# A change to a kernel

A Trainium2 kernel in Tile for eight cores. Each change is traced through the code before it is run; then its result is given, and at the end why.

## The inputs

From the reference program:

~~~python
kernel_name = 'mk_prb_d1_jaxref_r8_7519e2'
~~~

The reference program's inputs, by name, type and shape, before any split over the cores:

~~~text
L0_attn_x: bfloat16 [4, 1024, 128]
L0_attn_rby: bfloat16 [3]
L0_attn_Wq: bfloat16 [128, 128]
L0_attn_bq: bfloat16 [128]
L0_attn_Wk: bfloat16 [128, 128]
L0_attn_bk: bfloat16 [128]
L0_attn_Wv: bfloat16 [128, 128]
L0_attn_bv: bfloat16 [128]
L0_attn_Wo: bfloat16 [128, 128]
L0_attn_bo: bfloat16 [128]
L0_attn_ln_gamma: bfloat16 [128]
L0_attn_ln_beta: bfloat16 [128]
L0_ffn_gate_w: bfloat16 [128, 8]
L0_ffn_gate_b: bfloat16 [8]
L0_ffn_w1: bfloat16 [8, 128, 512]
L0_ffn_b1: bfloat16 [8, 512]
L0_ffn_w2: bfloat16 [8, 512, 128]
L0_ffn_b2: bfloat16 [8, 128]
~~~

## The kernel

This version passes the check below. Lines that stand in the diff are not repeated here, as marked.

~~~python
import math
from contextlib import ExitStack
import ml_dtypes
import numpy as np
import concourse.bass as bass
from concourse import mybir
from concourse.kernels.custom_comms.mesh import tile_mesh_allgather_device
F32 = mybir.dt.float32
BF16 = mybir.dt.bfloat16
I32 = mybir.dt.int32
U32 = mybir.dt.uint32
ALU = mybir.AluOpType
ACT = mybir.ActivationFunctionType
AX = mybir.AxisListType
EG = mybir.EngineType
SHIFT = 35.0
MEAN_LIMIT = 30.0
SPREAD_LIMIT = 85.0
EPS = 1e-5
# ... lines 20 to 25 stand in the diff
    nc = tc.nc
    out = outs[0]
    v, s, g, pe_, sy = nc.vector, nc.scalar, nc.gpsimd, nc.tensor, nc.sync
    x = ins["L0_attn_x"]
    with ExitStack() as ctx:
        P1 = ctx.enter_context(tc.sbuf_pool(name="p1", bufs=1))
        WK = ctx.enter_context(tc.sbuf_pool(name="wk", bufs=2))
        PT = ctx.enter_context(tc.sbuf_pool(name="pt", bufs=4))
        HT = ctx.enter_context(tc.sbuf_pool(name="ht", bufs=3))
        SL = ctx.enter_context(tc.sbuf_pool(name="slow", bufs=1))
        psS = ctx.enter_context(tc.psum_pool(name="psS", bufs=2))
        psA = ctx.enter_context(tc.psum_pool(name="psA", bufs=1))
        psF = ctx.enter_context(tc.psum_pool(name="psF", bufs=3))
        def sb(shape, dt, name):
            return P1.tile(shape, dt, name=name)
        def fbank(shape=(128, 512), dt=F32):
            return psF.tile(list(shape), dt, name="f", tag="f")
        p_idx = np.arange(128)
        cst = np.zeros((128, 10), dtype=np.float32)
        cst[:, 0] = 10000.0 ** (-2.0 * (2 * (p_idx // 2)) / 128.0) / (2.0 * math.pi)
        cst[:, 1] = 768.0 + 0.25 * (p_idx % 2)
        for i in range(8):
            cst[:, 2 + i] = ((p_idx // 8) % 8 == i)
        mats = np.concatenate([np.eye(128), (p_idx[:, None] // 8 == p_idx[None, :] // 8)], axis=1).astype(ml_dtypes.bfloat16)
        cst_d, mats_d = nc.inline_tensor(cst, name="cst"), nc.inline_tensor(mats, name="mats")
        own = nc.partition_id() % 2
        oth = 1 - own
        xt = sb([128, 2, 4, 128], BF16, "xt")
        xtf = xt[:].rearrange("p h j d -> p (h j d)")
        rby = sb([128, 3], BF16, "rby")
        ct = sb([128, 10], F32, "ct")
        cm = sb([128, 2, 128], BF16, "cm")
        wall = sb([128, 4, 128], BF16, "wall")
        colb = sb([128, 4], BF16, "colb")
        w1 = sb([128, 8, 512], BF16, "w1")
        w2 = sb([128, 8, 4, 128], BF16, "w2")
        b1 = sb([128, 8, 4], BF16, "b1")
        gw = sb([128, 8], BF16, "gw")
        gbias = sb([128, 8], BF16, "gbias")
        gb = sb([128, 2, 128], BF16, "gb")
        b2 = sb([128, 128], BF16, "b2")
        pos = sb([128, 512], F32, "pos")
        V = sb([128, 8, 16, 9], BF16, "V")
        ones = sb([128, 128], BF16, "ones")
        io8 = sb([128, 8], F32, "io8")
        mpad = sb([128, 4, 128], BF16, "mpad")
        sc = sb([128, 8], F32, "sc")
        warm = sb([128, 2], F32, "warm")
        u = sb([128, 2, 512], F32, "u")
        ph = sb([128, 2, 512], I32, "ph")
        offs = sb([128, 2], F32, "offs")
        peT = sb([128, 1024], BF16, "peT")
        xn = sb([128, 2, 4, 128], BF16, "xn")
        rstd = sb([128, 8], F32, "rstd")
        nmr = sb([128, 8], F32, "nmr")
        mv = sb([128, 8, 2], F32, "mv")
        wT = sb([128, 4, 128], BF16, "wT")
        cols = sb([128, 4], F32, "cols")
        sbq = sb([128, 1], F32, "sbq")
        sm0 = sb([128, 1], F32, "sm0")
        hT = sb([128, 1024], BF16, "hT")
        KT = sb([128, 1024], BF16, "KT")
        QT = sb([128, 512], BF16, "QT")
        QP = sb([128, 8, 512], BF16, "QP")
        xnTo = sb([128, 512], BF16, "xnTo")
        hbT = sb([128, 512], BF16, "hbT")
        acc = sb([128, 4, 128], F32, "acc")
        mask = sb([128, 4, 8], F32, "mask")
        maskT = sb([128, 512], BF16, "maskT")
        flagi = sb([128, 1], I32, "flagi")
        O = sb([128, 4, 128], BF16, "O")
        gam = sb([128, 128], F32, "gam")
        idb, bd = cm[:, 0], cm[:, 1]
        hm = ct[:, 2:10]
        def rsqrt_ops(dst, var, eps, n, tag):
            a = WK.tile([128, n], F32, name=tag + "a", tag=tag + "a")
            na = WK.tile([128, n], F32, name=tag + "n", tag=tag + "n")
            y = WK.tile([128, n], F32, name=tag + "y", tag=tag + "y")
            t = WK.tile([128, n], F32, name=tag + "t", tag=tag + "t")
            ops = [
                lambda: v.tensor_scalar(a[:], var, eps, None, op0=ALU.add),
                lambda: v.tensor_scalar(na[:], var, eps, -0.5, op0=ALU.add, op1=ALU.mult),
                lambda: v.tensor_scalar(t[:].bitcast(I32), a[:].bitcast(I32), 1, None, op0=ALU.logical_shift_right),
                lambda: v.tensor_scalar(y[:].bitcast(I32), t[:].bitcast(I32), -1.0, float(MAGIC), op0=ALU.mult, op1=ALU.add),
            ]
            for it in range(2):
                ops += [
                    lambda: v.tensor_tensor(t[:], y[:], y[:], op=ALU.mult),
                    lambda: v.tensor_tensor(t[:], t[:], na[:], op=ALU.mult),
                    lambda d=(dst if it == 1 else y[:]): v.scalar_tensor_tensor(d, t[:], 1.5, y[:], op0=ALU.add, op1=ALU.mult),
                ]
            return ops
# ... lines 118 to 229 stand in the diff
            groups += [(ci, i, kb, per) for i in range(8) for kb in range(0, 8, per)]
        NG = len(groups)
        ps_of, pt_of = {}, {}
        def scores(n):
            ci, i, kb, per = groups[n]
            j0, nj = CHUNKS[ci]
            t = ps_of.get(n)
            if t is None:
                t = psS.tile([128, 2, 512], F32, name="sg")
            for k in range(per):
                for hi in range(2):
                    r = slice(hi * 64, hi * 64 + 64)
                    pe_.matmul(t[:, hi, k * nj * 128:(k + 1) * nj * 128], KT[r, (kb + k) * 128:(kb + k + 1) * 128],
# ... lines 243 to 282 stand in the diff
            v.tensor_scalar(kb[:], kb[:], 1.0 / 1024.0, None, op0=ALU.mult)
            dk = sb([128, 1024], BF16, "dk")
            v.tensor_scalar(dk[:], KT[:], kb[:], None, op0=ALU.subtract)
            v.tensor_tensor(dk[:], dk[:], dk[:], op=ALU.mult)
            qq = sb([128, 512], BF16, "qq")
            v.tensor_tensor(qq[:], QT[:], QT[:], op=ALU.mult)
            qk = sb([128, 512], BF16, "qk")
            v.tensor_scalar(qk[:], QT[:], kb[:], None, op0=ALU.mult)
            mx = sb([128, 4], F32, "mx")
            yield
            for i, src in enumerate([dk[:, 0:512], dk[:, 512:1024], qq[:], qk[:]]):
                f = fbank()
                pe_.matmul(f[:], bd, src, start=True, stop=True)
                v.tensor_reduce(out=mx[:, i:i + 1], in_=f[:], op=ALU.max, axis=AX.X, apply_absolute_value=(i == 3))
                yield
            v.tensor_tensor(mx[:, 0:1], mx[:, 0:1], mx[:, 1:2], op=ALU.max)
            v.tensor_tensor(mx[:, 0:1], mx[:, 0:1], mx[:, 2:3], op=ALU.mult)
            v.tensor_scalar(mx[:, 0:1], mx[:, 0:1], SPREAD_LIMIT * SPREAD_LIMIT, None, op0=ALU.is_le)
            v.tensor_scalar(mx[:, 3:4], mx[:, 3:4], MEAN_LIMIT, None, op0=ALU.is_le)
            fl = sb([128, 1], BF16, "fl")
            v.tensor_tensor(fl[:], mx[:, 0:1], mx[:, 3:4], op=ALU.mult)
            f = fbank()
            pe_.matmul(f[:, 0:1], ones[:], fl[:], start=True, stop=True)
            v.tensor_copy(flagi[:], f[:, 0:1])
            yield
        def ffn():
            v.tensor_scalar(hbT[:], hT[:, 0:512], cols[:, 3:4], None, op0=ALU.add)
            v.tensor_scalar(sc[:, 3:4], rby[:, 2:3], 0.1 * math.sin(2.0 * math.pi * 0.5), 1.0, op0=ALU.mult, op1=ALU.add)
            v.tensor_scalar(sc[:, 4:5], rby[:, 1:2], 0.1 * EPS, EPS, op0=ALU.mult, op1=ALU.add)
            v.tensor_scalar(sc[:, 5:6], rby[:, 0:1], 0.1, 1.0, op0=ALU.mult, op1=ALU.add)
            v.scalar_tensor_tensor(sc[:, 5:6], rby[:, 2:3], 0.05, sc[:, 5:6], op0=ALU.mult, op1=ALU.add)
            v.tensor_scalar(gam[:], gb[:, 0], sc[:, 5:6], None, op0=ALU.mult)
            v.tensor_tensor(acc[:], xtf[:, bass.ds(own * 512, 512)].rearrange("p (j d) -> p j d", j=4), gb[:, 1:2, :].to_broadcast([128, 4, 128]), op=ALU.add)
            yield
            lg = sb([128, 4, 8], F32, "lg")
            f = fbank()
            for j in range(4):
                pe_.matmul(f[:, j * 8:j * 8 + 8], xnTo[:, j * 128:(j + 1) * 128], gw[:], start=True, stop=True)
            v.tensor_tensor(lg[:], f[:, 0:32].rearrange("p (j e) -> p j e", e=8),
                            gbias[:].unsqueeze(1).to_broadcast([128, 4, 8]), op=ALU.add)
            for j in range(4):
                m8 = WK.tile([128, 8], F32, name="m8")
                i8 = WK.tile([128, 8], U32, name="i8")
                f8 = WK.tile([128, 2], F32, name="f8")
                mk = WK.tile([128, 8], F32, name="mk")
                v.max(m8[:], lg[:, j])
                v.max_index(i8[:], m8[:], lg[:, j])
                v.tensor_copy(f8[:], i8[:, 0:2])
# ... lines 331 to 366 stand in the diff
            s.activation(pt[:, :, 0:w], ps_of[n][:, :, 0:w], ACT.Exp, bias=-SHIFT)
            pt_of[n] = pt
        avs = [None]
        rden = sb([128, 2, 2, 4], F32, "rden")
        def pv(n):
            pt = pt_of[n]
# ... lines 373 to 379 stand in the diff
                    for j in range(nj):
                        c = k * nj * 128 + j * 128
                        pe_.matmul(av[:, i % 2, hi, j], pt[:, hi, c:c + 128], V[:, kb + k, hi * 8 + i],
                                   start=(kb + k == 0 and i % 2 == 0 and hi == 0 and j == 0), stop=(kb + k == 7),
                                   skip_group_check=True)
            if kb + per == 8 and i % 2 == 1:
                v.reciprocal(rden[:, :, :, 0:nj], av[:, :, :, 0:nj, 8])
                for hi in range(2):
                    c = hi * 64 + (i - 1) * 8
                    v.tensor_tensor(O[:, j0:j0 + nj, c:c + 16].rearrange("p j (g d) -> p g j d", d=8),
                                    av[:, :, hi, 0:nj, 0:8], rden[:, :, hi, 0:nj].unsqueeze(3).to_broadcast([128, 2, nj, 8]),
                                    op=ALU.mult)
        ov = out.rearrange("b s d -> (b s) d").rearrange("(r p j) d -> p r j d", r=8, p=128, j=4)
        U = sb([128, 4, 128], F32, "U")
        mv2 = sb([128, 4, 2], F32, "mv2")
        rs2 = sb([128, 4], F32, "rs2")
        OT = sb([128, 4, 128], BF16, "OT")
        def project(ci):
            j0, nj = CHUNKS[ci]
            last = ci == len(CHUNKS) - 1
# ... lines 400 to 408 stand in the diff
                v.bn_aggr(mv2[:, j0 + j], st2[:])
            js = slice(j0, j0 + nj)
            if last:
                s.activation(rs2[:, js], mv2[:, js, 1], ACT.Sqrt, bias=sc[:, 4:5])
            for j in range(nj):
                v.scalar_tensor_tensor(U[:, j0 + j], yp[:, j], mv2[:, j0 + j, 0:1], gam[:], op0=ALU.subtract, op1=ALU.mult)
            if last:
                v.reciprocal(rs2[:, js], rs2[:, js])
            else:
                for op in rsqrt_ops(rs2[:, js], mv2[:, js, 1], sc[:, 4:5], nj, "r2"):
                    op()
        def send(ci):
            j0, nj = CHUNKS[ci]
            mine = sb([128, nj, 128], BF16, "mine%d" % ci)
            every = sb([128, 8, nj, 128], BF16, "every%d" % ci)
            for j in range(nj):
                v.scalar_tensor_tensor(mine[:, j], U[:, j0 + j], rs2[:, j0 + j:j0 + j + 1], acc[:, j0 + j],
                                       op0=ALU.mult, op1=ALU.add)
            tile_mesh_allgather_device(tc, every[:].rearrange("p r j d -> p r (j d)"), mine[:].rearrange("p j d -> p (j d)"),
# ... lines 428 to 433 stand in the diff
            QPf = QP[:].rearrange("p i q -> p (i q)")
            Vf = V[:].rearrange("p k h d -> p k (h d)")
            with tc.For_i(0, 32, 1) as ij:
                i, j = ij // 4, ij % 4
                qs = SL.tile([128, 128], BF16, name="qs")
                v.tensor_copy(qs[:], QPf[:, bass.ds(ij * 128, 128)])
                for hi in range(2):
                    r = slice(hi * 64, hi * 64 + 64)
# ... lines 442 to 475 stand in the diff
            v.memset(V[:, :, :, 0:8], 0.0)
# ... lines 477 to 494 stand in the diff
                pv(n)
                pv(n + 1)
# ... lines 497 to 510 stand in the diff
~~~

## The check

Each version is built for the chip and then run in the instruction-level simulator with its race detector on. The run must end, and the outputs must be finite and agree with the reference within bounds. A version can fail by a data race, a semaphore race, a deadlock, NaN or inf, wrong values, a read of memory that it has not written, or a refusal by the build. The simulator fills memory that was never written with NaN and refuses most reads of bytes that still belong to an earlier tile. Tile gives a tile its slot at its first write; tiles of one tag take their slots in the order in which the code first writes them, while other ready work may be reordered; a deadlock over slots is found when the kernel is built.

## Change 1, to the kernel above

~~~diff
--- before.py
+++ after.py
@@ -20,6 +20,7 @@
 MAGIC = 0x5F3759DF
 CHUNKS = [(0, 3), (3, 1)]
 GUARD_AT = 16
+PROJECT_AT = 68
 def input_shard_spec():
     return {"L0_attn_x": (("core_a", "core_b"), None, None)}
 def kernel(tc, ins, outs):
@@ -118,112 +119,105 @@
         with tc.manual_schedule(engines={EG.PE, EG.Activation, EG.DVE, EG.Pool}):
             xv = x[0].rearrange("(h p j) d -> p h j d", h=2, p=128, j=4)
             with nc.allow_non_contiguous_dma(reason="small bias"):
+                sy.dma_start(out=rby[:], in_=ins["L0_attn_rby"][None, :].to_broadcast([128, 3]))
+                s.dma_start(out=xt[:, 1], in_=xv[:, 1])
                 sy.dma_start(out=xt[:, 0], in_=xv[:, 0])
-                s.dma_start(out=xt[:, 1], in_=xv[:, 1])
-                sy.dma_start(out=rby[:], in_=ins["L0_attn_rby"][None, :].to_broadcast([128, 3]))
                 s.dma_start(out=ct[:], in_=cst_d[:, :])
                 sy.dma_start(out=cm[:].rearrange("p a b -> p (a b)"), in_=mats_d[:, :])
-                for i, n in ((1, "q"), (0, "k")):
+                for i, n in ((1, "q"), (0, "k"), (2, "v"), (3, "o")):
                     sy.dma_start(out=wall[:, i], in_=ins["L0_attn_W" + n][:, :])
-                    sy.dma_start(out=colb[:, 1 - i:2 - i], in_=ins["L0_attn_b" + n][:].unsqueeze(1))
-                for i, n in ((2, "v"), (3, "o")):
-                    sy.dma_start(out=wall[:, i], in_=ins["L0_attn_W" + n][:, :])
-                    sy.dma_start(out=colb[:, i:i + 1], in_=ins["L0_attn_b" + n][:].unsqueeze(1))
+                    k = {"q": 0, "k": 1, "v": 2, "o": 3}[n]
+                    sy.dma_start(out=colb[:, k:k + 1], in_=ins["L0_attn_b" + n][:].unsqueeze(1))
                 for q in range(4):
                     sy.dma_start(out=w1[:, 2 * q:2 * q + 2], in_=ins["L0_ffn_w1"][2 * q:2 * q + 2].rearrange("e h f -> h e f"))
                     sy.dma_start(out=w2[:, 2 * q:2 * q + 2],
                                  in_=ins["L0_ffn_w2"][2 * q:2 * q + 2].rearrange("e (p c) h -> p e c h", c=4))
                 g.iota(pos[:].rearrange("p (j q) -> p j q", j=4), pattern=[[1, 4], [4, 128]], base=0,
                        channel_multiplier=0, allow_small_or_imprecise_dtypes=True)
+                g.dma_start(out=gw[:], in_=ins["L0_ffn_gate_w"][:, :])
+                g.dma_start(out=gbias[:], in_=ins["L0_ffn_gate_b"][None, :].to_broadcast([128, 8]))
+                g.dma_start(out=b1[:], in_=ins["L0_ffn_b1"].rearrange("e (p c) -> p e c", c=4))
+                g.memset(b2[:], 0.0)
+                g.dma_start(out=gb[:, 0], in_=ins["L0_attn_ln_gamma"][None, :].to_broadcast([128, 128]))
+                g.dma_start(out=gb[:, 1], in_=ins["L0_attn_ln_beta"][None, :].to_broadcast([128, 128]))
+                g.dma_start(out=b2[0:8, :], in_=ins["L0_ffn_b2"][:, :])
                 g.memset(V[:, :, :, 8:9], 1.0)
                 pm = 0.1 * math.sin(2.0 * math.pi * 0.25)
                 v.memset(warm[:], 0.0)
                 s.activation(warm[:, 0:1], warm[:, 1:2], ACT.Sin)
-                def stats(dyn, k):
-                    for j in range(4):
-                        st = WK.tile([128, 6], F32, name="st%d" % (k * 4 + j))
-                        yield lambda st=st, j=j: v.bn_stats(st[:], xtf[:, bass.ds(dyn * 512 + j * 128, 128)])
-                        yield lambda st=st, j=j: v.bn_aggr(mv[:, k * 4 + j], st[:])
-                so = list(stats(own, 0))
-                for i in (0, 2, 1, 4, 3, 6, 5, 7):
-                    so[i]()
-                v.tensor_scalar(sc[:, 0:1], rby[:, 2:3], pm, 1.0, op0=ALU.mult, op1=ALU.add)
-                rs_own = rsqrt_ops(rstd[:, 0:4], mv[:, 0:4, 1], EPS, 4, "r10")
-                rs_oth = rsqrt_ops(rstd[:, 4:8], mv[:, 4:8, 1], EPS, 4, "r11")
-                st_o = list(stats(oth, 1))
-                rs_own[0]()
-                v.reciprocal(sc[:, 0:1], sc[:, 0:1])
-                rs_own[1]()
-                rs_own[2]()
-                v.tensor_tensor(sc[:, 0:1], sc[:, 0:1], ct[:, 0:1], op=ALU.mult)
-                rs_own[3]()
-                st_o[0]()
-                v.scalar_tensor_tensor(offs[:, 1:2], sc[:, 0:1], 512.0, ct[:, 1:2], op0=ALU.mult, op1=ALU.add)
-                v.tensor_copy(offs[:, 0:1], ct[:, 1:2])
+                sc_ops = [
+                    lambda: v.tensor_scalar(sc[:, 0:1], rby[:, 2:3], pm, 1.0, op0=ALU.mult, op1=ALU.add),
+                    lambda: v.reciprocal(sc[:, 0:1], sc[:, 0:1]),
+                    lambda: v.tensor_tensor(sc[:, 0:1], sc[:, 0:1], ct[:, 0:1], op=ALU.mult),
+                    lambda: v.scalar_tensor_tensor(offs[:, 1:2], sc[:, 0:1], 512.0, ct[:, 1:2], op0=ALU.mult, op1=ALU.add),
+                    lambda: v.tensor_copy(offs[:, 0:1], ct[:, 1:2]),
+                ]
+                scale_ops = [
+                    lambda: v.tensor_scalar(sc[:, 1:2], rby[:, 0:1], 0.1, 1.0, op0=ALU.mult, op1=ALU.add),
+                    lambda: v.scalar_tensor_tensor(sc[:, 1:2], rby[:, 1:2], 0.05, sc[:, 1:2], op0=ALU.mult, op1=ALU.add),
+                    lambda: v.scalar_tensor_tensor(sc[:, 1:2], rby[:, 2:3], 0.15, sc[:, 1:2], op0=ALU.mult, op1=ALU.add),
+                    lambda: v.tensor_scalar(sc[:, 1:2], sc[:, 1:2], 1.0 / math.sqrt(8.0), None, op0=ALU.mult),
+                    lambda: v.tensor_tensor(sm0[:], hm[:, 0:1], sc[:, 1:2], op=ALU.mult),
+                    lambda: v.tensor_copy(cols[:, 0:2], colb[:, 0:2]),
+                    lambda: v.tensor_tensor(sbq[:], cols[:, 0:1], sc[:, 1:2], op=ALU.mult),
+                ]
+                sts = []
+                for k in range(8):
+                    st = WK.tile([128, 6], F32, name="st%d" % k)
+                    dyn = own if k < 4 else oth
+                    v.bn_stats(st[:], xtf[:, bass.ds(dyn * 512 + (k % 4) * 128, 128)])
+                    sts.append(st)
+                    if k == 0:
+                        sc_ops.pop(0)()
+                    if k >= 1:
+                        v.bn_aggr(mv[:, k - 1], sts[k - 1][:])
+                    if k >= 3 and sc_ops:
+                        sc_ops.pop(0)()
+                v.bn_aggr(mv[:, 7], sts[7][:])
                 s.activation(u[:, 0], pos[:], ACT.Identity, scale=sc[:, 0:1], bias=offs[:, bass.ds(own, 1)])
                 s.activation(u[:, 1], pos[:], ACT.Identity, scale=sc[:, 0:1], bias=offs[:, bass.ds(oth, 1)])
-                rs_own[4]()
-                st_o[2]()
-                rs_own[5]()
-                st_o[1]()
-                rs_own[6]()
-                st_o[4]()
-                rs_own[7]()
-                st_o[3]()
-                st_o[6]()
-                rs_own[8]()
-                v.tensor_scalar(ph[:, 0], u[:, 0].bitcast(I32), 18, 18, op0=ALU.logical_shift_left, op1=ALU.logical_shift_right)
-                rs_own[9]()
-                st_o[5]()
-                st_o[7]()
+                def phase(k):
+                    v.tensor_scalar(ph[:, k], u[:, k].bitcast(I32), 18, 18, op0=ALU.logical_shift_left, op1=ALU.logical_shift_right)
+                    s.activation(peT[:, k * 512:k * 512 + 512], ph[:, k], ACT.Sin, scale=-6.283185 / 16384.0, bias=3.1415925)
+                rs = rsqrt_ops(rstd[:], mv[:, :, 1], EPS, 8, "r1")
+                for k, op in enumerate(rs):
+                    op()
+                    if k == 4:
+                        phase(0)
+                    elif k == 8:
+                        phase(1)
+                    elif k not in (0, len(rs) - 1) and scale_ops:
+                        scale_ops.pop(0)()
+                v.scalar_tensor_tensor(nmr[:, 4:8], mv[:, 4:8, 0], -1.0, rstd[:, 4:8], op0=ALU.mult, op1=ALU.mult)
                 for j in range(4):
                     v.tensor_scalar(xn[:, 0, j], xtf[:, bass.ds(own * 512 + j * 128, 128)], mv[:, j, 0:1], rstd[:, j:j + 1],
                                     op0=ALU.subtract, op1=ALU.mult)
-                v.tensor_scalar(ph[:, 1], u[:, 1].bitcast(I32), 18, 18, op0=ALU.logical_shift_left, op1=ALU.logical_shift_right)
-                wps = fbank((128, 2, 128), BF16)
-                for i in range(2):
-                    pe_.transpose(wps[:, 1 - i], wall[:, 1 - i], idb)
-                s.copy(wT[:, 0:2], wps[:])
-                s.activation(peT[:, 0:512], ph[:, 0], ACT.Sin, scale=-6.283185 / 16384.0, bias=3.1415925)
-                s.activation(peT[:, 512:1024], ph[:, 1], ACT.Sin, scale=-6.283185 / 16384.0, bias=3.1415925)
-                s.activation(warm[:, 0:1], peT[:, 1023:1024], ACT.Exp)
+                for j in range(4):
+                    g.tensor_scalar(xn[:, 1, j], xtf[:, bass.ds(oth * 512 + j * 128, 128)], rstd[:, 4 + j:5 + j], nmr[:, 4 + j:5 + j],
+                                    op0=ALU.mult, op1=ALU.add)
+                for op in scale_ops:
+                    op()
+                for i in (0, 2):
+                    wps = fbank((128, 2, 128), BF16)
+                    for k in (1, 0):
+                        pe_.transpose(wps[:, k], wall[:, i + k], idb)
+                    if i == 2:
+                        s.activation(warm[:, 0:1], peT[:, 1023:1024], ACT.Exp)
+                    s.copy(wT[:, i:i + 2], wps[:])
                 tpo = fbank((128, 4, 128), BF16)
                 for j in range(4):
                     pe_.transpose(tpo[:, j], xn[:, 0, j], idb)
-                rs_oth[0]()
-                v.tensor_scalar(sc[:, 1:2], rby[:, 0:1], 0.1, 1.0, op0=ALU.mult, op1=ALU.add)
-                rs_oth[1]()
-                rs_oth[2]()
-                v.scalar_tensor_tensor(sc[:, 1:2], rby[:, 1:2], 0.05, sc[:, 1:2], op0=ALU.mult, op1=ALU.add)
-                rs_oth[3]()
                 v.tensor_tensor(hT[:, 0:512], tpo[:].rearrange("p j q -> p (j q)"), peT[:, 0:512], op=ALU.add)
                 qp = fbank()
                 pe_.matmul(qp[:], wT[:, 1], hT[:, 0:512], start=True, stop=True)
                 kp = psS.tile([128, 2, 512], F32, name="sg")
                 pe_.matmul(kp[:, 0], wT[:, 0], hT[:, 0:512], start=True, stop=True)
-                v.scalar_tensor_tensor(sc[:, 1:2], rby[:, 2:3], 0.15, sc[:, 1:2], op0=ALU.mult, op1=ALU.add)
-                rs_oth[4]()
-                v.tensor_scalar(sc[:, 1:2], sc[:, 1:2], 1.0 / math.sqrt(8.0), None, op0=ALU.mult)
-                rs_oth[5]()
-                v.tensor_copy(cols[:, 0:2], colb[:, 0:2])
-                rs_oth[6]()
-                v.tensor_tensor(sm0[:], hm[:, 0:1], sc[:, 1:2], op=ALU.mult)
-                rs_oth[7]()
-                v.tensor_tensor(sbq[:], cols[:, 0:1], sc[:, 1:2], op=ALU.mult)
-                rs_oth[8]()
                 v.tensor_scalar(QP[:, 0], qp[:], cols[:, 0:1], sm0[:], op0=ALU.add, op1=ALU.mult)
                 s.activation(KT[:, 0:512], kp[:, 0], ACT.Identity, bias=cols[:, 1:2])
-                rs_oth[9]()
                 s.activation(QT[:], qp[:], ACT.Identity, scale=sc[:, 1:2], bias=sbq[:])
-                v.scalar_tensor_tensor(nmr[:, 4:8], mv[:, 4:8, 0], -1.0, rstd[:, 4:8], op0=ALU.mult, op1=ALU.mult)
+                vp = fbank((128, 4, 128))
                 for j in range(4):
-                    g.tensor_scalar(xn[:, 1, j], xtf[:, bass.ds(oth * 512 + j * 128, 128)], rstd[:, 4 + j:5 + j], nmr[:, 4 + j:5 + j],
-                                    op0=ALU.mult, op1=ALU.add)
-                wps2 = fbank((128, 2, 128), BF16)
-                for i in range(2):
-                    pe_.transpose(wps2[:, i], wall[:, 2 + i], idb)
-                v.tensor_copy(wT[:, 2:4], wps2[:])
-                v.tensor_copy(xnTo[:], tpo[:].rearrange("p j q -> p (j q)"))
+                    pe_.matmul(vp[:, j], hT[:, j * 128:(j + 1) * 128], wT[:, 2], start=True, stop=True)
         groups = []
         for ci, (j0, nj) in enumerate(CHUNKS):
             per = max(1, 4 // nj)
@@ -243,40 +237,29 @@
                                QP[r, i, j0 * 128:(j0 + nj) * 128], start=True, stop=True)
             ps_of[n] = t
         with tc.manual_schedule(engines={EG.PE, EG.Activation, EG.DVE, EG.Pool}):
-            with nc.allow_non_contiguous_dma(reason="small bias"):
-                scores(0)
-                tpx = fbank((128, 4, 128), BF16)
-                for j in range(4):
-                    pe_.transpose(tpx[:, j], xn[:, 1, j], idb)
-                v.tensor_tensor(hT[:, 512:1024], tpx[:].rearrange("p j q -> p (j q)"), peT[:, 512:1024], op=ALU.add)
-                vps = []
-                for h in range(2):
-                    vp = fbank((128, 4, 128))
-                    if h == 1:
-                        kp2 = fbank()
-                        pe_.matmul(kp2[:], wT[:, 0], hT[:, 512:1024], start=True, stop=True)
-                        v.tensor_scalar(KT[:, 512:1024], kp2[:], cols[:, 1:2], None, op0=ALU.add)
-                    for j in range(4):
-                        k = h * 4 + j
-                        pe_.matmul(vp[:, j], hT[:, k * 128:(k + 1) * 128], wT[:, 2], start=True, stop=True)
-                    v.tensor_copy(V[:, h * 4:h * 4 + 4, :, 0:8], vp[:].rearrange("p j (h d) -> p j h d", d=8))
-                    if h == 0:
-                        scores(1)
-                v.tensor_copy(cols[:, 2:4], colb[:, 2:4])
-                for i in range(1, 3):
-                    g.tensor_scalar(QP[:, i], QT[:], hm[:, i:i + 1], 1.0, op0=ALU.mult, op1=ALU.mult)
-                g.memset(ones[:], 1.0)
-                g.iota(io8[:], pattern=[[1, 8]], base=0, channel_multiplier=0, allow_small_or_imprecise_dtypes=True)
-                g.memset(mpad[:], 0.0)
-                g.memset(b2[:], 0.0)
-                g.dma_start(out=gw[:], in_=ins["L0_ffn_gate_w"][:, :])
-                g.dma_start(out=gbias[:], in_=ins["L0_ffn_gate_b"][None, :].to_broadcast([128, 8]))
-                g.dma_start(out=b1[:], in_=ins["L0_ffn_b1"].rearrange("e (p c) -> p e c", c=4))
-                g.dma_start(out=gb[:, 0], in_=ins["L0_attn_ln_gamma"][None, :].to_broadcast([128, 128]))
-                g.dma_start(out=gb[:, 1], in_=ins["L0_attn_ln_beta"][None, :].to_broadcast([128, 128]))
-                g.dma_start(out=b2[0:8, :], in_=ins["L0_ffn_b2"][:, :])
-                for i in range(3, 8):
-                    g.tensor_scalar(QP[:, i], QT[:], hm[:, i:i + 1], 1.0, op0=ALU.mult, op1=ALU.mult)
+            scores(0)
+            v.tensor_copy(xnTo[:], tpo[:].rearrange("p j q -> p (j q)"))
+            tpx = fbank((128, 4, 128), BF16)
+            for j in range(4):
+                pe_.transpose(tpx[:, j], xn[:, 1, j], idb)
+            v.tensor_tensor(hT[:, 512:1024], tpx[:].rearrange("p j q -> p (j q)"), peT[:, 512:1024], op=ALU.add)
+            v.tensor_copy(V[:, 0:4, :, 0:8], vp[:].rearrange("p j (h d) -> p j h d", d=8))
+            scores(1)
+            kp2 = fbank()
+            pe_.matmul(kp2[:], wT[:, 0], hT[:, 512:1024], start=True, stop=True)
+            v.tensor_scalar(KT[:, 512:1024], kp2[:], cols[:, 1:2], None, op0=ALU.add)
+            vp = fbank((128, 4, 128))
+            for j in range(4):
+                pe_.matmul(vp[:, j], hT[:, 512 + j * 128:640 + j * 128], wT[:, 2], start=True, stop=True)
+            v.tensor_copy(V[:, 4:8, :, 0:8], vp[:].rearrange("p j (h d) -> p j h d", d=8))
+            v.tensor_copy(cols[:, 2:4], colb[:, 2:4])
+            for i in range(1, 3):
+                g.tensor_scalar(QP[:, i], QT[:], hm[:, i:i + 1], 1.0, op0=ALU.mult, op1=ALU.mult)
+            g.memset(ones[:], 1.0)
+            g.iota(io8[:], pattern=[[1, 8]], base=0, channel_multiplier=0, allow_small_or_imprecise_dtypes=True)
+            g.memset(mpad[:], 0.0)
+            for i in range(3, 8):
+                g.tensor_scalar(QP[:, i], QT[:], hm[:, i:i + 1], 1.0, op0=ALU.mult, op1=ALU.mult)
         def guard():
             kb = sb([128, 1], F32, "kb")
             v.tensor_reduce(out=kb[:], in_=KT[:], op=ALU.add, axis=AX.X)
@@ -331,36 +314,47 @@
                 v.tensor_scalar(mk[:], io8[:], f8[:, 0:1], None, op0=ALU.is_equal)
                 v.scalar_tensor_tensor(mask[:, j], io8[:], f8[:, 1:2], mk[:], op0=ALU.is_equal, op1=ALU.max)
             v.tensor_copy(mpad[:, :, 0:8], mask[:])
-            yield
-            f = fbank((128, 4, 128), BF16)
-            for j in range(4):
-                pe_.transpose(f[:, j], mpad[:, j], idb)
-            v.tensor_copy(maskT[:].rearrange("p (j q) -> p j q", j=4), f[:])
-            f = fbank()
-            for j in range(4):
-                pe_.matmul(f[:, j * 128:(j + 1) * 128], maskT[:, j * 128:(j + 1) * 128], b2[:], start=True, stop=True)
-            v.tensor_tensor(acc[:], acc[:], f[:].rearrange("p (j d) -> p j d", j=4), op=ALU.add)
-            yield
             b1f = sb([128, 8, 4], F32, "b1f")
             v.tensor_copy(b1f[:], b1[:])
-            for e in range(8):
-                h1 = HT.tile([128, 4, 512], BF16, name="h1")
+            yield
+            h1 = {}
+            l2 = {}
+            def up(e, c):
+                if c == 0:
+                    h1[e] = HT.tile([128, 4, 512], BF16, name="h1")
+                f = fbank()
+                pe_.matmul(f[:], w1[:, e].rearrange("p (q c) -> p q c", c=4)[:, :, c], xnTo[:], start=True, stop=True)
+                v.tensor_scalar(h1[e][:, c], f[:], b1f[:, e, c:c + 1], 0.0, op0=ALU.add, op1=ALU.max)
+            def down(e, j):
+                if j == 0:
+                    l2[e] = fbank()
+                f = l2[e]
                 for c in range(4):
+                    pe_.matmul(f[:, j * 128:(j + 1) * 128], h1[e][:, c, j * 128:(j + 1) * 128], w2[:, e, c],
+                               start=(c == 0), stop=(c == 3))
+                v.scalar_tensor_tensor(acc[:, j], f[:, j * 128:(j + 1) * 128], mask[:, j, e:e + 1], acc[:, j],
+                                       op0=ALU.mult, op1=ALU.add)
+            def mask_bias(step):
+                if step == 0:
+                    f = fbank((128, 4, 128), BF16)
+                    for j in range(4):
+                        pe_.transpose(f[:, j], mpad[:, j], idb)
+                    v.tensor_copy(maskT[:].rearrange("p (j q) -> p j q", j=4), f[:])
+                else:
                     f = fbank()
-                    pe_.matmul(f[:], w1[:, e].rearrange("p (q c) -> p q c", c=4)[:, :, c], xnTo[:], start=True, stop=True)
-                    v.tensor_scalar(h1[:, c], f[:], b1f[:, e, c:c + 1], 0.0, op0=ALU.add, op1=ALU.max)
-                    yield
-                f = fbank()
-                for j in range(4):
-                    for c in range(4):
-                        pe_.matmul(f[:, j * 128:(j + 1) * 128], h1[:, c, j * 128:(j + 1) * 128], w2[:, e, c],
-                                   start=(c == 0), stop=(c == 3))
-                    if j < 3:
+                    for j in range(4):
+                        pe_.matmul(f[:, j * 128:(j + 1) * 128], maskT[:, j * 128:(j + 1) * 128], b2[:], start=True, stop=True)
+                    v.tensor_tensor(acc[:], acc[:], f[:].rearrange("p (j d) -> p j d", j=4), op=ALU.add)
+            for e in range(9):
+                for c in range(4):
+                    if e < 8:
+                        up(e, c)
                         yield
-                for j in range(4):
-                    v.scalar_tensor_tensor(acc[:, j], f[:, j * 128:(j + 1) * 128], mask[:, j, e:e + 1], acc[:, j],
-                                           op0=ALU.mult, op1=ALU.add)
-                yield
+                    if e > 0:
+                        down(e - 1, c)
+                        yield
+                    elif c >= 2:
+                        mask_bias(c - 2)
         def probs(n):
             w = groups[n][3] * CHUNKS[groups[n][0]][1] * 128
             pt = PT.tile([128, 2, 512], BF16, name="pt")
@@ -373,7 +367,7 @@
             ci, i, kb, per = groups[n]
             j0, nj = CHUNKS[ci]
             if kb == 0 and i % 2 == 0:
-                avs[0] = psA.tile([128, 2, 2, 4, 9], F32, name="av")
+                avs[0] = psA.tile([128, 2, 2, 4, 9], F32, name="av", tag="av")
             av = avs[0]
             for k in range(per):
                 for hi in range(2):
@@ -400,9 +394,12 @@
             ot = fbank((128, 4, 128), BF16)
             yp = fbank((128, 4, 128))
             for j in range(nj):
-                pe_.matmul(yp[:, j], hbT[:, (j0 + j) * 128:(j0 + j + 1) * 128], idb, start=True, stop=False)
                 pe_.transpose(ot[:, j], O[:, j0 + j], idb)
                 v.tensor_scalar(OT[:, j0 + j], ot[:, j], cols[:, 2:3], sc[:, 3:4], op0=ALU.add, op1=ALU.mult)
+            if not last:
+                yield
+            for j in range(nj):
+                pe_.matmul(yp[:, j], hbT[:, (j0 + j) * 128:(j0 + j + 1) * 128], idb, start=True, stop=False)
                 pe_.matmul(yp[:, j], OT[:, j0 + j], wT[:, 3], start=False, stop=True)
                 st2 = WK.tile([128, 6], F32, name="st2")
                 v.bn_stats(st2[:], yp[:, j])
@@ -428,6 +425,8 @@
                                        "R p f -> S p R f", replica_groups=[list(range(8))])
             sy.dma_start(out=ov[:, 0:4, j0:j0 + nj], in_=every[:, 0:4])
             s.dma_start(out=ov[:, 4:8, j0:j0 + nj], in_=every[:, 4:8])
+        def abank(shape=(128, 512), dt=F32):
+            return psA.tile(list(shape), dt, name="av", tag="av")
         def slow_path():
             Os = SL.tile([128, 4, 128], BF16, name="Os")
             Osf = Os[:].rearrange("p j d -> p (j d)")
@@ -442,34 +441,34 @@
                     m2 = SL.tile([128, 2], F32, name="m2")
                     m = SL.tile([128, 1], F32, name="m")
                     pr = SL.tile([128, 1024], BF16, name="pr")
-                    sps = []
-                    for c in range(2):
-                        sp = fbank()
-                        pe_.matmul(sp[:], qs[r, :], KT[r, c * 512:(c + 1) * 512], start=True, stop=True)
-                        v.tensor_reduce(out=m2[:, c:c + 1], in_=sp[:], op=ALU.max, axis=AX.X)
-                        sps.append(sp)
-                    v.tensor_tensor(m[:], m2[:, 0:1], m2[:, 1:2], op=ALU.max)
-                    v.tensor_scalar(m[:], m[:], -1.0, None, op0=ALU.mult)
-                    for c in range(2):
-                        s.activation(pr[:, c * 512:(c + 1) * 512], sps[c][:], ACT.Exp, bias=m[:])
+                    for c in range(4):
+                        sp = abank()
+                        pe_.matmul(sp[:], qs[r, :], KT[r, c % 2 * 512:c % 2 * 512 + 512], start=True, stop=True)
+                        if c < 2:
+                            v.tensor_reduce(out=m2[:, c:c + 1], in_=sp[:], op=ALU.max, axis=AX.X)
+                        if c == 1:
+                            v.tensor_tensor(m[:], m2[:, 0:1], m2[:, 1:2], op=ALU.max)
+                            v.tensor_scalar(m[:], m[:], -1.0, None, op0=ALU.mult)
+                        if c >= 2:
+                            s.activation(pr[:, c % 2 * 512:c % 2 * 512 + 512], sp[:], ACT.Exp, bias=m[:])
                     prT = SL.tile([128, 8, 128], BF16, name="prT")
                     for c in range(2):
-                        tp = fbank((128, 4, 128), BF16)
+                        tp = abank((128, 4, 128), BF16)
                         for k in range(4):
                             pe_.transpose(tp[:, k], pr[:, (4 * c + k) * 128:(4 * c + k + 1) * 128], idb)
                         v.tensor_copy(prT[:, 4 * c:4 * c + 4], tp[:])
-                    op = fbank()
+                    op = abank()
                     for k in range(8):
                         pe_.matmul(op[:, 0:9], prT[:, k], Vf[:, k, bass.ds(i * 9 + hi * 72, 9)], start=(k == 0), stop=(k == 7))
                     rr = SL.tile([128, 1], F32, name="rr")
                     v.reciprocal(rr[:], op[:, 8:9])
                     v.tensor_scalar(Osf[:, bass.ds(j * 128 + i * 8 + hi * 64, 8)], op[:, 0:8], rr[:], None, op0=ALU.mult)
             OsT = SL.tile([128, 4, 128], BF16, name="OsT")
-            tp = fbank((128, 4, 128), BF16)
+            tp = abank((128, 4, 128), BF16)
             for j in range(4):
                 pe_.transpose(tp[:, j], Os[:, j], idb)
             v.tensor_scalar(OsT[:], tp[:], sc[:, 3:4], None, op0=ALU.mult)
-            f = fbank()
+            f = abank()
             pe_.matmul(f[:], wT[:, 3], OsT[:].rearrange("p j q -> p (j q)"), start=True, stop=True)
             v.tensor_tensor(hbT[:], hbT[:], f[:], op=ALU.add)
             v.memset(QP[:], 0.0)
@@ -477,18 +476,19 @@
             v.memset(O[:], 0.0)
         gd, bg = guard(), ffn()
         n_first = sum(1 for gr in groups if gr[0] == 0)
-        for n in range(0, NG, 2):
-            if n == GUARD_AT:
-                for _ in gd:
-                    pass
-                flag = nc.values_load(flagi[0:1, 0:1], min_val=0, max_val=128)
-                with tc.If(flag < 128):
-                    slow_path()
-                    scores(n)
-                    scores(n + 1)
-            probs(n)
-            probs(n + 1)
-            with tc.manual_schedule(engines={EG.PE}):
+        first_proj = None
+        with tc.manual_schedule(engines={EG.PE}):
+            for n in range(0, NG, 2):
+                if n == GUARD_AT:
+                    for _ in gd:
+                        pass
+                    flag = nc.values_load(flagi[0:1, 0:1], min_val=0, max_val=128)
+                    with tc.If(flag < 128):
+                        slow_path()
+                        scores(n)
+                        scores(n + 1)
+                probs(n)
+                probs(n + 1)
                 if n + 2 < NG:
                     scores(n + 2)
                     scores(n + 3)
@@ -497,14 +497,18 @@
                 if n < GUARD_AT:
                     next(gd, None)
                     next(gd, None)
+                if n >= 2:
+                    next(bg, None)
                 if n >= 4:
                     next(bg, None)
-                    next(bg, None)
-            if n == n_first + 2:
-                project(0)
-            if n == NG - 6:
-                for _ in bg:
-                    pass
-                send(0)
-        project(1)
+                if n == PROJECT_AT:
+                    first_proj = project(0)
+                    next(first_proj)
+                if n == PROJECT_AT + 2:
+                    next(first_proj, None)
+                    for _ in bg:
+                        pass
+                    send(0)
+            for _ in project(1):
+                pass
         send(1)
~~~

### Trace

1. The diff in order.
   - New constant `PROJECT_AT = 68`.
   - Head: the input DMAs are reordered, the Pool DMAs and `memset(b2)` move up, and the statistics loop covers eight blocks with one `rsqrt_ops(..., 8, "r1")`. `sc_ops`/`scale_ops` lists are interleaved, `wps` becomes a two-trip loop, and the first `vp` moves into the head (psF tag "f").
   - Second block: `xnTo` is copied here, with `tpx`, `kp2` and the second `vp`.
   - `ffn`: becomes `up`/`down`/`mask_bias`, with `l2[e]` a psF tile held over several steps.
   - `av` gets an explicit tag, and `project` becomes a generator.
   - `slow_path` takes psA banks through `abank`.
   - Main loop: one PE `manual_schedule` now encloses the If, `project` and `send(0)`.

2. Does the weight and bias indexing still agree? `wall[:, 1]` holds q, 0 k, 2 v, 3 o. `colb` was written at `1 - i` for q and k (q 0, k 1) and at i for v and o. The new dict gives q 0, k 1, v 2, o 3, the same. `wps[:, k]` takes `wall[:, i + k]` and goes to `wT[:, i:i + 2]`, so `wT` indices 0..3 match `wall`. Nothing is displaced.

3. Do the popped lists run completely, ahead of their readers?
   - `sc_ops` has five entries: one at k=0, then k=3, 4, 5, 6. All precede the `u` activations, which read `sc[:, 0:1]` and `offs`.
   - `rsqrt_ops` gives 4 + 6 = 10 ops. k=4 and k=8 call `phase`; k=1, 2, 3, 5, 6, 7 pop six of seven `scale_ops`. The last, `sbq`, runs in `for op in scale_ops`, before `QT`.
   - `sm0` is the fifth entry and `cols[:, 0:2]` the sixth, both before `QP[:, 0]`.
   - `rstd` is complete before `nmr` and both `xn` halves.

   Every name is written before its first read.

4. Statistics tiles: WK has two buffers. If all `st` tiles share a tag, trip 0 writes slot 0; trip 1 writes slot 1, then aggregates 0; trip 2 takes slot 0, already freed by that aggregate. Trip 7 writes, then aggregates 6, and the trailing line aggregates 7. No trip needs a third slot.

5. Can the head lock up on tag "f" (3 slots), with all four engines in code order? First writes: `wps`(0), `wps`(2), `tpo`, `qp`, `vp`, `tpx`, `kp2`, `vp`.
   - Take slots S0, S1, S2 for the first three. `qp` takes S0 after the first `s.copy`, and `vp` S1 after the second; ACT reaches both after the Sins, which wait on no PE result.
   - `tpo` is released by the `xnTo` copy, which precedes the DVE op on `tpx`. `tpx` can therefore take S2.
   - `kp2` takes S0, freed by `QP[:, 0]` and `QT`. The second `vp` takes the slot that the `hT[:, 512:1024]` add on `tpx` frees, ahead of the `V[:, 0:4]` copy.
   - PE runs `scores(0)` before `tpx`; it needs `KT[:, 0:512]` and `QP[:, 0]`, both issued earlier.
   - In psS, `kp` and `scores(0)` hold two slots, and `scores(1)` takes `kp`'s after the KT activation.

   No cycle appears.

6. Pool order: iota, DMAs, `memset(b2)`, the b2 DMA into rows 0:8, the `V` ones, four `xn[:, 1, j]`, then `QP`. `b2` overlaps between memset and DMA, and Tile tracks that dependency. All Pool operands are SBUF, as the Trainium skill's PSUM page requires. The `V` copies write columns 0:8, the memset 8:9.

7. Main loop counts. Chunk 0 has per=1, so 64 groups; chunk 1 has per=4, so 16; NG=80. At n=62 `pv(63)` finishes chunk 0, and `project(0)` starts at n=68, after O's columns for `j0..2` exist. n=70 resumes past its only yield, drains `bg`, and sends. `project(1)` has `last` true, never yields, and its body runs under `for _ in`. `rs2`, `U` and `acc` are thus complete before each send.

8. Does `l2[e]` starve psF while PE is in fixed order? For e=1: `up(1,0)`, `down(0,0)` opens `l2[0]`, then `up(1,1)`, `down(0,1)`, up to `down(0,3)`. Three up tiles are opened while `l2[0]` lives. A strict ring would put `up(1,3)` on `l2[0]`'s slot, whose release needs `down(0,3)` later on PE. But slots come from a free pool: `l2` holds one and up tiles turn over in the other two, each released by one DVE op depending only on earlier PE work. At n=68/70, `ot` and `yp` join; `ot`'s release needs only its transposes and the DVE ops that read them, all issued before the yield. During guard steps the extra `f` is equally short-lived. Closed by the free-pool allocation.

9. Data in that pipeline. `h1[e]` is opened at `up(e,0)` and last read by `down(e,3)`, before `h1[e+2]`; two of three HT slots are live. Each `down` runs c=0..3 as a closed accumulation group before the next j starts in that bank. By the Trainium skill's PSUM page a start clears bits, not data, so finished columns survive. DVE reading column j while PE writes j+1 shares a bank, but both touch one Tile tile, so the accesses are serialized. `mask_bias` runs at e=0, c=2 and 3, before the first `down`; `mask`, `mpad`, `b1f` and `b2` are written earlier. e=8 runs only downs, finishing expert 7.

10. Slow path on psA, one slot. At n=16, groups 0..15 (i=0, 1) are finished and their `av` read by the reciprocal and products. Group 16 is i=2, kb=0, so `pv(16)` opens a fresh `av` after the If; no av is live across the branch. Inside, `sp` c=0 is reduced before c=1; c=1 gives `m`; c=2 and 3 recompute the scores with `c % 2 * 512` and exponentiate into `pr` halves 0 and 1. Each tile's last reader precedes the next tile's first write. 512 fp32 is one bank, so PSUM stays 4 + 1 + 3 = 8 banks. An `l2` live across the If is no longer contended. `scores(16)`/`scores(17)` reuse their existing psS tiles.

11. `project`: `ot` and `yp` are separate banks. Each j opens `yp[:, j]` with `hbT`, closes it with `OT`, and only then goes to the next j. The changed order keeps the group intact. `hbT` was written in ffn's first segment at n=2, before the n=16 branch adds to it.

12. The If, its For_i and `send(0)` now sit inside a PE manual schedule. The printed lines only pin PE to code order, and step 10 shows that order consistent; whether the builder accepts the nesting is not printed.

13. Weighing: no fault was found that holds on any schedule. The riskiest new access is the long-lived `l2[e]` among rotating up tiles; free-pool slots and the short DVE releases close it. Nesting control flow in the manual schedule is the remaining uncertainty. The forecast is a pass.

Verdict before the run: it passes the check (chance of passing: 77 in 100).

### Result

The version passed the check.

## Why change 1 passed

A near version deadlocked:

~~~text
concourse.bass_interp.DeadlockException: Deadlock detected!
Tile f_684 (needed by I-665, BassTileConditionalBlock from kernel.py::484) is waiting for a slot of tag 'f' (without tag= or offset=, a tile's tag is its name) of pool 'psF' (bufs=3); only 1 of that tag's slots is held (by f_609), but this control-flow block can't start until as many are free as its body uses.
If the tiles on a line above must be live at the same time, raise bufs= for their tag or give some of them another tag.
Core 0, ins I-775, InstActivation from kernel.py::361 deadlocked waiting for instruction I-770, InstMatmult from kernel.py::236 to complete in instruction I-775
[cut]
~~~

From that version to this one (the hunks that bear on the fault; one other is left out):

~~~diff
--- before.py
+++ after.py
@@ -368,5 +368,5 @@
             j0, nj = CHUNKS[ci]
             if kb == 0 and i % 2 == 0:
-                avs[0] = psA.tile([128, 2, 2, 4, 9], F32, name="av")
+                avs[0] = psA.tile([128, 2, 2, 4, 9], F32, name="av", tag="av")
             av = avs[0]
             for k in range(per):
@@ -426,4 +426,6 @@
             sy.dma_start(out=ov[:, 0:4, j0:j0 + nj], in_=every[:, 0:4])
             s.dma_start(out=ov[:, 4:8, j0:j0 + nj], in_=every[:, 4:8])
+        def abank(shape=(128, 512), dt=F32):
+            return psA.tile(list(shape), dt, name="av", tag="av")
         def slow_path():
             Os = SL.tile([128, 4, 128], BF16, name="Os")
@@ -440,21 +442,21 @@
                     m = SL.tile([128, 1], F32, name="m")
                     pr = SL.tile([128, 1024], BF16, name="pr")
-                    sps = []
-                    for c in range(2):
-                        sp = fbank()
-                        pe_.matmul(sp[:], qs[r, :], KT[r, c * 512:(c + 1) * 512], start=True, stop=True)
-                        v.tensor_reduce(out=m2[:, c:c + 1], in_=sp[:], op=ALU.max, axis=AX.X)
-                        sps.append(sp)
-                    v.tensor_tensor(m[:], m2[:, 0:1], m2[:, 1:2], op=ALU.max)
-                    v.tensor_scalar(m[:], m[:], -1.0, None, op0=ALU.mult)
-                    for c in range(2):
-                        s.activation(pr[:, c * 512:(c + 1) * 512], sps[c][:], ACT.Exp, bias=m[:])
+                    for c in range(4):
+                        sp = abank()
+                        pe_.matmul(sp[:], qs[r, :], KT[r, c % 2 * 512:c % 2 * 512 + 512], start=True, stop=True)
+                        if c < 2:
+                            v.tensor_reduce(out=m2[:, c:c + 1], in_=sp[:], op=ALU.max, axis=AX.X)
+                        if c == 1:
+                            v.tensor_tensor(m[:], m2[:, 0:1], m2[:, 1:2], op=ALU.max)
+                            v.tensor_scalar(m[:], m[:], -1.0, None, op0=ALU.mult)
+                        if c >= 2:
+                            s.activation(pr[:, c % 2 * 512:c % 2 * 512 + 512], sp[:], ACT.Exp, bias=m[:])
                     prT = SL.tile([128, 8, 128], BF16, name="prT")
                     for c in range(2):
-                        tp = fbank((128, 4, 128), BF16)
+                        tp = abank((128, 4, 128), BF16)
                         for k in range(4):
                             pe_.transpose(tp[:, k], pr[:, (4 * c + k) * 128:(4 * c + k + 1) * 128], idb)
                         v.tensor_copy(prT[:, 4 * c:4 * c + 4], tp[:])
-                    op = fbank()
+                    op = abank()
                     for k in range(8):
                         pe_.matmul(op[:, 0:9], prT[:, k], Vf[:, k, bass.ds(i * 9 + hi * 72, 9)], start=(k == 0), stop=(k == 7))
@@ -463,9 +465,9 @@
                     v.tensor_scalar(Osf[:, bass.ds(j * 128 + i * 8 + hi * 64, 8)], op[:, 0:8], rr[:], None, op0=ALU.mult)
             OsT = SL.tile([128, 4, 128], BF16, name="OsT")
-            tp = fbank((128, 4, 128), BF16)
+            tp = abank((128, 4, 128), BF16)
             for j in range(4):
                 pe_.transpose(tp[:, j], Os[:, j], idb)
             v.tensor_scalar(OsT[:], tp[:], sc[:, 3:4], None, op0=ALU.mult)
-            f = fbank()
+            f = abank()
             pe_.matmul(f[:], wT[:, 3], OsT[:].rearrange("p j q -> p (j q)"), start=True, stop=True)
             v.tensor_tensor(hbT[:], hbT[:], f[:], op=ALU.add)
@@ -496,7 +498,7 @@
                     next(gd, None)
                     next(gd, None)
+                if n >= 2:
+                    next(bg, None)
                 if n >= 4:
-                    next(bg, None)
-                if n >= 6:
                     next(bg, None)
                 if n == PROJECT_AT:
~~~

The easiest place to break is `with tc.If(flag < 128):` at n=16. Before it, `bg` gets 1 `next` at n=2 and 2 in each of the 6 trips n=4 to 14: 13 in all. The thirteenth stops after `up(1, 3)`. So `l2[0]`, opened by `down(0, 0)`, still holds a psF slot until `down(0, 3)`, which PE, in code order, issues after the If.

The message gives the rule: a control-flow block "can't start until as many are free as its body uses". In the near version `slow_path` took its banks with `fbank()`. Its body needs, by the message, all three of psF, while one is held by `f_609`. There 11 `next` calls stop after `up(1, 2)`, so `f_609` is likely `l2[0]`. The If waits for that slot, and its release waits behind the If. The stuck activation and matmul are likely `probs` waiting on `scores(n)` inside the If.

This version still has `l2[0]` live. What keeps it right is `psA.tile(list(shape), dt, name="av", tag="av")` in `abank`: the body needs no psF slot, and takes the one psA slot instead. That is free because `pv(15)` ended its `av` and `pv(16)` comes later. Recomputing the scores for c=2 and 3 lets one slot serve.

The kernel before the change used `fbank()` there too. Its 12 `next` calls stopped after the first `up` of e=1, with no down tile open.

On a chip. No chip run of this version is shown, and a pass in the simulator leaves that open.

The trace in hindsight. No step that the result turns on is false. Step 10 decided it: "An `l2` live across the If is no longer contended", with psA free at n=16. It did not state the block's reservation rule, and step 13 ranked a lesser risk highest, the rotation among up tiles. Free-pool slots alone, step 8's closure, did not save the near version, which had two free psF slots and still deadlocked.

Step 4's shared tag is only a condition; the message says a tile's tag is its name, so `st0` to `st7` have separate tags. Step 8 is wrong in one detail, that `ot` and `yp` join the rotation with `l2` at n=68/70: `bg` has 66 yields and its 67th `next`, at n=68, ends it before `project(0)`. The result settles step 12's doubt: the build accepts the nesting.

To carry over. When a generator's pool tile can stay open across a Tile If, count the steps taken before the branch and check that every tag used in the If body has all the slots the body needs free, apart from those that the body's own existing tiles hold (as `scores(16)`/`scores(17)` reuse theirs), without work that comes after the If on an engine held in code order.
